# A change to a kernel

A Trainium2 kernel in Tile for eight cores. Each change is traced through the code before it is run; then its result is given, and at the end why.

## The inputs

From the reference program:

~~~python
kernel_name = 'mk_adaln_d1_jaxref_r8_f36996'
_drawn_inputs = setup_float32
def setup_float32(seed: int=0):
    np.random.seed(seed)
    _w = jnp.asarray
    def _L0_attn_setup():
        import jax, jax.numpy as jnp
        import numpy as np
        NH = 16
        key = jax.random.key(0)
        ks = jax.random.split(key, 5)
        B, T, D = (2, 256, 256)
        scale = 0.02
        return {'x': jax.random.normal(ks[0], (B, T, D), dtype=jnp.float32), 'Wq': jax.random.normal(ks[1], (D, D), dtype=jnp.float32) * scale, 'Wk': jax.random.normal(ks[2], (D, D), dtype=jnp.float32) * scale, 'Wv': jax.random.normal(ks[3], (D, D), dtype=jnp.float32) * scale, 'Wo': jax.random.normal(ks[4], (D, D), dtype=jnp.float32) * scale}
    _L0_attn_in = _L0_attn_setup()
    def _L0_ffn_setup():
        import jax, jax.numpy as jnp
        import numpy as np
        TOP_K = 2
        key = jax.random.key(0)
        ks = jax.random.split(key, 5)
        B, S, D, F, E = (2, 128, 256, 512, 8)
        scale_in = 1.0 / np.sqrt(D)
        scale_f = 1.0 / np.sqrt(F)
        return {'hidden_states': jax.random.normal(ks[0], (B, S, D), dtype=jnp.float32), 'gate_w': jax.random.normal(ks[1], (D, E), dtype=jnp.float32) * scale_in, 'w1': jax.random.normal(ks[2], (E, D, F), dtype=jnp.float32) * scale_in, 'w3': jax.random.normal(ks[3], (E, D, F), dtype=jnp.float32) * scale_in, 'w2': jax.random.normal(ks[4], (E, F, D), dtype=jnp.float32) * scale_f}
    _L0_ffn_in = _L0_ffn_setup()
    _L0_c = _w((lambda *s: np.random.randn(*s).astype(np.float32) * 0.05)(4, 256))
    _L0_wmod = _w((lambda *s: np.random.randn(*s).astype(np.float32) * 0.05)(256, 6 * 256) * 256 ** (-0.5))
    _d = {'L0_attn_x': _L0_attn_in['x'], 'L0_attn_Wq': _L0_attn_in['Wq'], 'L0_attn_Wk': _L0_attn_in['Wk'], 'L0_attn_Wv': _L0_attn_in['Wv'], 'L0_attn_Wo': _L0_attn_in['Wo'], 'L0_ffn_gate_w': _L0_ffn_in['gate_w'], 'L0_ffn_w1': _L0_ffn_in['w1'], 'L0_ffn_w3': _L0_ffn_in['w3'], 'L0_ffn_w2': _L0_ffn_in['w2'], 'L0_c': _L0_c, 'L0_wmod': _L0_wmod}
    _x0 = _d['L0_attn_x']
    _d['L0_attn_x'] = jax.random.normal(jax.random.fold_in(jax.random.key(0), 1), (4, 512, 256), dtype=_x0.dtype)
    del _x0
    return _d
def setup_float32(seed=0):
    import zlib
    import numpy as np
    out = dict(_drawn_inputs(seed))
    spreads = {}
    factors = {'L0_attn_Wq': 8.0, 'L0_attn_Wk': 8.0, 'L0_attn_Wv': 8.0, 'L0_attn_Wo': 8.0}
    for name, (base, spread) in spreads.items():
        noise = np.random.default_rng([zlib.crc32(name.encode()), seed]).standard_normal(out[name].shape)
        drawn = base * np.exp(spread * noise) if base else spread * noise
        out[name] = jnp.asarray(drawn.astype(out[name].dtype))
    for name, factor in factors.items():
        out[name] = (out[name] * factor).astype(out[name].dtype)
    return out
def setup_inputs():
    return {k: jnp.asarray(v).astype(jnp.bfloat16) for k, v in setup_float32(0).items()}
~~~

## The kernel

This version passes the check below. Lines that stand in the diff are not repeated here, as marked.

~~~python
import numpy as np
import ml_dtypes
import concourse.bass as bass
from concourse import mybir
F32 = mybir.dt.float32
BF16 = mybir.dt.bfloat16
ACT = mybir.ActivationFunctionType
ALU = mybir.AluOpType
AX = mybir.AxisListType
NE = 8
def input_shard_spec():
    return {
        "L0_attn_x": (("core_a", "core_b"), None, None),
        "L0_c": (("core_a", "core_b"), None),
    }
def kernel(tc, ins, outs):
    nc = tc.nc
    x, c = ins["L0_attn_x"], ins["L0_c"]
    wq, wk, wv, wo = (ins["L0_attn_W" + n] for n in "qkvo")
    gw, w1, w3, w2 = (ins["L0_ffn_" + n] for n in ("gate_w", "w1", "w3", "w2"))
    wmod = ins["L0_wmod"]
    out = outs[0]
    p = np.arange(128)
    k32 = np.arange(32)
    cb = np.zeros((128, 456), np.float32)
    cb[:, 0:128] = np.eye(128)
    cb[:, 128:136] = np.arange(8)[None, :]
# ... lines 28 to 41 stand in the diff
        cf[h, :, 0] = 0.25 * even
        cf[h, :, 1] = 0.25 * (1 - even)
        cf[h, :, 2] = h
        cf[h, :, 3] = 1 - h
        cf[h, :, 4] = -30000.0 * (1 - h)
        cf[h, :, 5] = -30000.0 * h
    cft = nc.inline_tensor(cf.reshape(256, 6), name="const_f")
    pid = nc.sync.partition_id()
    h = nc.sync.snap(pid % 2)
# ... lines 51 to 66 stand in the diff
        wm = sb.tile([128, 2, 1536], BF16, name="wm")
        gws = sb.tile([128, 2, 8], BF16, name="gws")
        xr = x[0]
# ... lines 70 to 87 stand in the diff
            b = sb.tile([128, 2, 512], BF16, name=f"w3_{e}")
            d = sb.tile([128, 4, 256], BF16, name=f"w2_{e}")
            nc.sync.dma_start(out=a[:], in_=w1[e].rearrange("(k p) f -> p k f", p=128))
            nc.sync.dma_start(out=b[:], in_=w3[e].rearrange("(k p) f -> p k f", p=128))
            nc.sync.dma_start(out=d[:], in_=w2[e].rearrange("(k p) f -> p k f", p=128))
            w1s.append(a); w3s.append(b); w2s.append(d)
        ident = cbs[:, 0:128]
# ... lines 95 to 100 stand in the diff
        nc.vector.tensor_scalar(th[:], th[:], 0.5, 0.5, ALU.mult, ALU.add)
        nc.vector.tensor_tensor(sc[:], th[:], cT[:], ALU.mult)
        modp = pb([128, 12])
        mod = sb.tile([128, 12], F32, name="mod")
        def mod_cols(js):
            for j in js:
                for k in range(2):
                    nc.tensor.matmul(modp[:, j:j + 1], lhsT=wm[:, k, j * 128:(j + 1) * 128],
                                     rhs=sc[:, k:k + 1], start=(k == 0), stop=(k == 1))
        mod_cols(range(4))
        nc.vector.tensor_copy(mod[:, 0:2], modp[:, 0:2])
        nc.vector.tensor_scalar(mod[:, 2:4], modp[:, 2:4], 1.0, None, ALU.add)
        wT = sb.tile([128, 4, 2, 256], BF16, name="wT")
        def wtrans(w, src):
            t = pb([128, 2, 256], BF16)
            for k in range(2):
# ... lines 117 to 123 stand in the diff
        mhalf = sb.tile([128, 4], F32, name="mhalf")
        nc.gpsimd.memset(mhalf[:], -0.5)
        xn = sb.tile([128, 4, 256], BF16, name="xn")
        hT = sb.tile([128, 2, 512], BF16, name="hT")
        def rstd(dst, var, n):
            t = wkp.tile([128, n], F32, name="rt", tag=f"rt{n}")
            nc.vector.tensor_scalar(t[:], var, 1e-5, None, ALU.add)
            nc.gpsimd.tensor_tensor(dst, t[:], mhalf[:, 0:n], ALU.pow)
        for i in range(4):
            nc.vector.bn_stats(st[:, i, :], xb[:, i, :])
            nc.vector.bn_aggr(mv[:, i, :], st[:, i, :])
# ... lines 135 to 150 stand in the diff
        Vx = sb.tile([128, 2, 272], BF16, name="Vx")
        nc.gpsimd.memset(Va[:], 1.0)
# ... lines 153 to 263 stand in the diff
            nc.vector.tensor_tensor(mm[:, 2], mpd[:, cc, :, 1, :], mpa[:, cc], ALU.max)
            nc.vector.scalar_tensor_tensor(mm[:, 0], mpx[:, cc], cfs[:, 4:5], mpd[:, cc, :, 0, :], ALU.add, ALU.max)
            nc.vector.scalar_tensor_tensor(f(mm[:, 1]), f(mpx[:, cc]), cfs[:, 5:6], f(mm[:, 2]), ALU.add, ALU.max)
            nc.vector.tensor_scalar(f(mm[:, 2]), f(mm[:, 0]), cfs[:, 2:3], None, ALU.mult)
            nc.vector.scalar_tensor_tensor(f(mm[:, 2]), f(mm[:, 1]), cfs[:, 3:4], f(mm[:, 2]), ALU.mult, ALU.add)
            nc.vector.tensor_copy(mt[:, cc, :, :, 0:2], mm[:])
            t = pb([128, 3, 128], BF16)
# ... lines 271 to 337 stand in the diff
        def norm(cc):
            den = wkp.tile([128, 16], F32, name="den", tag="den")
            Ov = Os[cc][:].rearrange("p (s h d) -> p s h d", s=2, h=8)
            dv = den[:].rearrange("p (s h) -> p s h", s=2)
            nc.vector.reciprocal(dv, Ov[:, :, :, 16])
            for sl in range(2):
                nc.vector.tensor_tensor(zz[:, sl, cc * 128:(cc + 1) * 128].rearrange("p (h d) -> p h d", h=8),
                                        Ov[:, sl, :, 0:16], dv[:, sl].unsqueeze(2).to_broadcast([128, 8, 16]), ALU.mult)
        Vf = [Va[:, i].rearrange("p h d -> p (h d)") for i in range(4)]
        x2 = sb.tile([128, 2, 256], F32, name="x2")
        mine = sb.tile([128, 2, 256], BF16, name="mine")
        def finish_attn(s):
            z = zz[:, s]
            zT = wkp.tile([128, 2, 128], BF16, name="zT", tag="zT")
            t = pb([128, 2, 128], BF16)
            for k in range(2):
                nc.tensor.transpose(t[:, k, :], z[:, k * 128:(k + 1) * 128], ident)
            nc.vector.tensor_copy(zT[:], t[:])
            ap = pb([128, 256])
            for k in range(2):
                nc.tensor.matmul(ap[:], lhsT=zT[:, k, :], rhs=wT[:, 3, k, :], start=(k == 0), stop=(k == 1))
            nc.vector.tensor_tensor(x2[:, s, :], ap[:], xb[:, 2 * s, :], ALU.add)
        def ln2_gate(s):
            st2 = wkp.tile([128, 6], F32, name="st2", tag="st2")
            mv2 = wkp.tile([128, 2], F32, name="mv2", tag="mv2")
            rs2 = wkp.tile([128, 1], F32, name="rs2", tag="rs2")
            xn2 = wkp.tile([128, 256], BF16, name="xn2", tag="xn2")
            h2 = wkp.tile([128, 2, 128], BF16, name="h2", tag="h2")
            nc.vector.bn_stats(st2[:], x2[:, s, :])
            nc.vector.bn_aggr(mv2[:], st2[:])
            rstd(rs2[:], mv2[:, 1:2], 1)
            nc.vector.tensor_scalar(xn2[:], x2[:, s, :], mv2[:, 0:1], rs2[:], ALU.subtract, ALU.mult)
            t = pb([128, 2, 128], BF16)
            for k in range(2):
                nc.tensor.transpose(t[:, k, :], xn2[:, k * 128:(k + 1) * 128], ident)
            for k in range(2):
                nc.vector.tensor_scalar(h2[:, k, :], t[:, k, :], mod[:, 8 + k:9 + k], mod[:, 6 + k:7 + k],
                                        ALU.mult, ALU.add)
            lp = pb([128, 8])
            for k in range(2):
                nc.tensor.matmul(lp[:], lhsT=h2[:, k, :], rhs=gws[:, k, :], start=(k == 0), stop=(k == 1))
            lg = wkp.tile([128, 8], F32, name="lg", tag="lg")
            m8 = wkp.tile([128, 8], F32, name="m8", tag="m8")
            i8 = wkp.tile([128, 8], mybir.dt.uint32, name="i8", tag="i8")
            i8f = wkp.tile([128, 8], F32, name="i8f", tag="i8f")
            ex = wkp.tile([128, 8], F32, name="ex", tag="ex")
            dn = wkp.tile([128, 8], F32, name="dn", tag="dn")
            sm = wkp.tile([128, 1], F32, name="sm", tag="sm")
            nm = wkp.tile([128, 1], F32, name="nm", tag="nm")
            oh = wkp.tile([128, 2, 8], BF16, name="oh", tag="oh")
            sel = wkp.tile([128, 8], BF16, name="sel", tag="sel")
            posm = wkp.tile([128, 8], BF16, name="posm", tag="posm")
            cmb = wkp.tile([128, 8], BF16, name="cmb", tag="cmb")
            G = wkp.tile([128, 8, 64], BF16, name="G", tag="G", bufs=2)
            GW = wkp.tile([128, 8, 64], BF16, name="GW", tag="GW", bufs=2)
            nc.vector.tensor_copy(lg[:], lp[:])
            nc.vector.max(m8[:], lg[:])
            nc.vector.max_index(i8[:], m8[:], lg[:])
            nc.vector.tensor_copy(i8f[:], i8[:])
            for j in range(2):
                nc.vector.tensor_scalar(oh[:, j], iota8, i8f[:, j:j + 1], None, ALU.is_equal)
            nc.vector.tensor_tensor(sel[:], oh[:, 0], oh[:, 1], ALU.add)
            pp = pb([128, 8])
            nc.tensor.matmul(pp[:], lhsT=before, rhs=sel[:], start=True, stop=True)
            nc.vector.scalar_tensor_tensor(posm[:], pp[:], 1.0, sel[:], ALU.add, ALU.mult)
            nc.vector.tensor_tensor(G[:], iota64.unsqueeze(1).to_broadcast([128, 8, 64]),
                                    posm[:].unsqueeze(2).to_broadcast([128, 8, 64]), ALU.is_equal)
            nc.vector.tensor_scalar(nm[:], m8[:, 0:1], -0.5, None, ALU.mult)
            nc.scalar.activation(ex[:], m8[:], ACT.Tanh, bias=nm[:], scale=0.5)
            nc.vector.tensor_scalar(dn[:], ex[:], -1.0, 1.0, ALU.mult, ALU.add)
            nc.vector.reciprocal(dn[:], dn[:])
            nc.vector.scalar_tensor_tensor(ex[:], ex[:], 1.0, dn[:], ALU.add, ALU.mult)
            nc.vector.tensor_reduce(sm[:], ex[:], AX.X, ALU.add)
            nc.vector.reciprocal(sm[:], sm[:])
            nc.vector.tensor_scalar(ex[:, 0:2], ex[:, 0:2], sm[:], None, ALU.mult)
            nc.vector.tensor_scalar(cmb[:], oh[:, 0], ex[:, 0:1], None, ALU.mult)
            nc.vector.scalar_tensor_tensor(cmb[:], oh[:, 1], ex[:, 1:2], cmb[:], ALU.mult, ALU.add)
            nc.gpsimd.tensor_tensor(GW[:], G[:], cmb[:].unsqueeze(2).to_broadcast([128, 8, 64]), ALU.mult)
            return xn2, G, GW
        def ffn(s, xn2, G, GW):
            X = wkp.tile([128, 2, 512], BF16, name="X", tag="X", bufs=2)
# ... lines 419 to 429 stand in the diff
            nc.vector.tensor_copy(GT[:], gt[:])
            hids = []
            ys = []
            def down(pr):
                yp = pb([128, 256])
                for f in range(4):
                    for i in range(2):
                        nc.tensor.matmul(yp[64 * i:64 * i + 64, :], lhsT=hids[pr][:, i, f, :],
                                         rhs=w2s[2 * pr + i][:, f, :], start=(f == 0), stop=(f == 3),
                                         tile_position=(0, 64 * i), skip_group_check=True)
                y = wkp.tile([128, 256], BF16, name="y", tag="y", bufs=4)
# ... lines 441 to 458 stand in the diff
            down(3)
            acc = pb([128, 256])
# ... lines 461 to 494 stand in the diff
        r1 = ln2_gate(1)
        ffn(0, *r0)
        ffn(1, *r1)
        every = sb.tile([128, 8, 512], BF16, name="every")
        with tc.collective(replica_groups=[list(range(8))], shared_outs=[every[:]], sems=1) as cc:
            (recv,) = cc.sems
            cc.remote_dma_broadcast_einops(every[:], mine[:].rearrange("p s d -> p (s d)"), remote_sem=recv,
                                           repeat="R p f -> S p R f")
            cc.wait_inc(recv, 16, acquire=[every[:]])
        ev = every[:].rearrange("p (b h) (s d) -> p b h s d", h=2, s=2)
        for hh in range(2):
            for s in range(2):
                r0 = hh * 128 if s == 0 else (3 - hh) * 128
                nc.sync.dma_start(out=out[:, r0:r0 + 128, :].rearrange("b p d -> p b d"), in_=ev[:, :, hh, s, :])
~~~

## The check

Each version is built for the chip and then run in the instruction-level simulator with its race detector on. The run must end, and the outputs must be finite and agree with the reference within bounds. A version can fail by a data race, a semaphore race, a deadlock, NaN or inf, wrong values, a read of memory that it has not written, or a refusal by the build. The simulator fills memory that was never written with NaN and refuses most reads of bytes that still belong to an earlier tile. Tile gives a tile its slot at its first write; tiles of one tag take their slots in the order in which the code first writes them, while other ready work may be reordered; a deadlock over slots is found when the kernel is built.

## Change 1, to the kernel above

~~~diff
--- before.py
+++ after.py
@@ -28,14 +28,19 @@
     cb[:, 136:264] = (p[:, None] < p[None, :])
     cb[:, 264:328] = np.arange(1, 65)[None, :]
     cbt = nc.inline_tensor(cb.astype(ml_dtypes.bfloat16), name="const_bf")
-    ce = np.zeros((32, 14, 128), np.float32)
+    ce = np.zeros((32, 11, 128), np.float32)
     for g in range(4):
         ce[:, g, :] = (p[None, :] == 32 * g + k32[:, None])
-        ce[:, 4 + g, :] = np.where(p[None, :] > 32 * g + k32[:, None], -30000.0, 0.0)
-        ce[:, 8 + g, :] = np.where(p[None, :] < 32 * g + k32[:, None], -30000.0, 0.0)
-    ce[0, 12, :] = -1.0
-    ce[1, 13, :] = -1.0
-    cet = nc.inline_tensor(np.tile(ce.reshape(32, 14 * 128), (4, 1)).astype(ml_dtypes.bfloat16), name="const_mask")
+        ce[g, 4, :] = (p // 32 == g)
+        ce[g, 5, :] = np.where(p >= 32 * (g + 1), -30000.0, 0.0)
+    ce[:, 6, 0:32] = np.where(k32[None, :] > k32[:, None], -30000.0, 0.0)
+    ce[:, 6, 32:64] = np.where(k32[None, :] < k32[:, None], -30000.0, 0.0)
+    for par in range(2):
+        ce[par, 7 + par, :] = -1.0
+        ce[par, 9 + par, :] = -1.0
+        for g in range(1, 4):
+            ce[2 + g, 9 + par, :] = (p // 32 == g)
+    cet = nc.inline_tensor(np.tile(ce.reshape(32, 11 * 128), (4, 1)).astype(ml_dtypes.bfloat16), name="const_mask")
     cf = np.zeros((2, 128, 6), np.float32)
     even = ((p // 16) % 2 == 0).astype(np.float32)
     for h in range(2):
@@ -51,16 +56,16 @@
     with (
         tc.sbuf_pool(name="sb", bufs=1) as sb,
         tc.sbuf_pool(name="wk", bufs=3) as wkp,
-        tc.psum_pool(name="psA", bufs=3) as psA,
+        tc.psum_pool(name="psA", bufs=6) as psA,
         tc.psum_pool(name="psB", bufs=2) as psB,
     ):
-        def pa(dt=F32, n=1024):
+        def pa(dt=F32, n=512):
             return psA.tile([128, n], dt, name="pa", tag="a")
         def pb(shape, dt=F32):
             return psB.tile(shape, dt, name="pb", tag="b")
         xb = sb.tile([128, 4, 256], BF16, name="xb")
         cbs = sb.tile([128, 456], BF16, name="cbs")
-        ces = sb.tile([128, 14, 128], BF16, name="ces")
+        ces = sb.tile([128, 11, 128], BF16, name="ces")
         cfs = sb.tile([128, 6], F32, name="cfs")
         wn = sb.tile([128, 4, 2, 256], BF16, name="wn")
         cT = sb.tile([128, 2], BF16, name="cT")
@@ -70,18 +75,18 @@
         offs = [h * 128, (1 - h) * 128, (3 - h) * 128, (2 - 2 * h) * 128]
         for i in range(4):
             nc.sync.dma_start(out=xb[:, i, :], in_=xr[bass.ds(offs[i], 128), :])
-        nc.gpsimd.dma_start(out=cT[:], in_=c[0, :].rearrange("(k p) -> p k", p=128))
-        nc.scalar.dma_start(out=cbs[:], in_=cbt[:, :])
+        wmr = wmod.rearrange("(k p) n -> p k n", p=128)
+        nc.scalar.dma_start(out=cT[:], in_=c[0, :].rearrange("(k p) -> p k", p=128))
         nc.scalar.dma_start(out=wn[:, 1], in_=wk.rearrange("(k p) i -> p k i", p=128))
         nc.scalar.dma_start(out=wn[:, 0], in_=wq.rearrange("(k p) i -> p k i", p=128))
+        nc.gpsimd.dma_start(out=cbs[:], in_=cbt[:, :])
+        nc.scalar.dma_start(out=wm[:, :, 0:512], in_=wmr[:, :, 0:512])
         nc.sync.dma_start(out=cfs[:], in_=cft[bass.ds(h * 128, 128), :])
-        wmr = wmod.rearrange("(k p) n -> p k n", p=128)
-        nc.scalar.dma_start(out=wm[:, :, 0:512], in_=wmr[:, :, 0:512])
-        nc.scalar.dma_start(out=wn[:, 2], in_=wv.rearrange("(k p) i -> p k i", p=128))
-        nc.scalar.dma_start(out=wn[:, 3], in_=wo.rearrange("(k p) i -> p k i", p=128))
+        nc.sync.dma_start(out=ces[:].rearrange("p a b -> p (a b)"), in_=cet[:, :])
+        nc.sync.dma_start(out=wn[:, 2], in_=wv.rearrange("(k p) i -> p k i", p=128))
+        nc.gpsimd.dma_start(out=gws[:], in_=gw.rearrange("(k p) e -> p k e", p=128))
         nc.sync.dma_start(out=wm[:, :, 512:1536], in_=wmr[:, :, 512:1536])
-        nc.scalar.dma_start(out=ces[:].rearrange("p a b -> p (a b)"), in_=cet[:, :])
-        nc.gpsimd.dma_start(out=gws[:], in_=gw.rearrange("(k p) e -> p k e", p=128))
+        nc.sync.dma_start(out=wn[:, 3], in_=wo.rearrange("(k p) i -> p k i", p=128))
         w1s, w3s, w2s = [], [], []
         for e in range(NE):
             a = sb.tile([128, 2, 512], BF16, name=f"w1_{e}")
@@ -95,6 +100,9 @@
         iota8 = cbs[:, 128:136]
         before = cbs[:, 136:264]
         iota64 = cbs[:, 264:328]
+        warm = sb.tile([128, 1], F32, name="warm")
+        nc.gpsimd.memset(warm[:], 0.0)
+        nc.scalar.activation(warm[:], warm[:], ACT.Tanh)
         th = sb.tile([128, 2], F32, name="th")
         sc = sb.tile([128, 2], BF16, name="sc")
         nc.scalar.activation(th[:], cT[:], ACT.Tanh, scale=0.5)
@@ -117,7 +125,7 @@
                 for oc in range(2):
                     nc.tensor.transpose(t[:, k, oc * 128:(oc + 1) * 128],
                                         src[:, oc, k * 128:(k + 1) * 128], ident)
-            nc.vector.tensor_copy(wT[:, w], t[:])
+            nc.scalar.copy(wT[:, w], t[:])
         st = sb.tile([128, 4, 6], F32, name="st")
         mv = sb.tile([128, 4, 2], F32, name="mv")
         rs = sb.tile([128, 4], F32, name="rs")
@@ -135,16 +143,20 @@
         for w in (1, 0):
             wtrans(w, wn[:, w])
         rstd(rs[:], mv[:, :, 1], 4)
-        tp = pa(BF16).rearrange("p (k t) -> p k t", k=2)
+        nmr = sb.tile([128, 4], F32, name="nmr")
+        nc.vector.scalar_tensor_tensor(nmr[:], mv[:, :, 0], -1.0, rs[:], ALU.mult, ALU.mult)
+        tps = [pa(BF16, 512) for _ in range(2)]
         for i in range(4):
-            nc.vector.tensor_scalar(xn[:, i, :], xb[:, i, :], mv[:, i, 0:1], rs[:, i:i + 1],
-                                    ALU.subtract, ALU.mult)
-            for k in range(2):
-                nc.tensor.transpose(tp[:, k, i * 128:(i + 1) * 128], xn[:, i, k * 128:(k + 1) * 128], ident)
-        for k in range(2):
-            nc.vector.tensor_scalar(hT[:, k, :], tp[:, k, :], mod[:, 2 + k:3 + k], mod[:, k:k + 1],
-                                    ALU.mult, ALU.add)
-        wtrans(2, wn[:, 2])
+            if i % 2 == 0:
+                nc.vector.tensor_scalar(xn[:, i, :], xb[:, i, :], mv[:, i, 0:1], rs[:, i:i + 1],
+                                        ALU.subtract, ALU.mult)
+            else:
+                nc.scalar.activation(xn[:, i, :], xb[:, i, :], ACT.Identity, scale=rs[:, i:i + 1],
+                                     bias=nmr[:, i:i + 1])
+            for k in range(2):
+                nc.tensor.transpose(tps[k][:, i * 128:(i + 1) * 128], xn[:, i, k * 128:(k + 1) * 128], ident)
+        nc.vector.tensor_scalar(hT[:, 0, :], tps[0][:], mod[:, 2:3], mod[:, 0:1], ALU.mult, ALU.add)
+        nc.scalar.activation(hT[:, 1, :], tps[1][:], ACT.Identity, scale=mod[:, 3:4], bias=mod[:, 1:2])
         KT = sb.tile([128, 2, 512], BF16, name="KT")
         Qm = sb.tile([128, 2, 2, 3, 128], BF16, name="Qm")
         Va = sb.tile([128, 4, 16, 17], BF16, name="Va")
@@ -153,111 +165,164 @@
         mt = sb.tile([128, 2, 3, 4, 32], BF16, name="mt")
         mT = sb.tile([128, 2, 3, 128], BF16, name="mT")
         nc.gpsimd.memset(mt[:], 0.0)
-        for cc in range(2):
-            kq = pa()
-            kp = kq[:, 0:512]
-            qp = kq[:, 512:768].rearrange("p (s t) -> p s t", s=2)
-            for k in range(2):
-                nc.tensor.matmul(kp, lhsT=wT[:, 1, k, cc * 128:(cc + 1) * 128], rhs=hT[:, k, :],
-                                 start=(k == 0), stop=(k == 1))
+        for g in range(1, 4):
+            nc.gpsimd.memset(mt[0:32 * g, :, :, :, 2 + g], -30000.0)
+        def qkproj(cc):
+            kp = pa()
+            qp = pa()[:, 0:256].rearrange("p (s t) -> p s t", s=2)
             for k in range(2):
                 nc.tensor.matmul(qp, lhsT=wT[:, 0, k, cc * 128:(cc + 1) * 128],
                                  rhs=hT[:, k, :].rearrange("p (a b t) -> p a b t", a=2, b=2)[:, :, 0],
                                  start=(k == 0), stop=(k == 1))
-            nc.scalar.copy(KT[:, cc], kp)
-            for par in range(2):
-                nc.vector.tensor_scalar(Qm[:, par, cc, 0:2, :], qp, cfs[:, par:par + 1], None, ALU.mult)
+            nc.vector.tensor_scalar(Qm[:, 0, cc, 0:2, :], qp, cfs[:, 0:1], None, ALU.mult)
+            nc.scalar.activation(Qm[:, 1, cc, 0:2, :], qp, ACT.Copy, scale=cfs[:, 1:2])
+            for k in range(2):
+                nc.tensor.matmul(kp[:], lhsT=wT[:, 1, k, cc * 128:(cc + 1) * 128], rhs=hT[:, k, :],
+                                 start=(k == 0), stop=(k == 1))
+            nc.scalar.copy(KT[:, cc], kp[:])
             Qc = Qm[:, :, cc]
-            nc.vector.tensor_scalar(Qc[:, :, 2], Qc[:, :, 0], cfs[:, 2:3], None, ALU.mult)
+            nc.gpsimd.tensor_scalar(Qc[:, :, 2], Qc[:, :, 0], cfs[:, 2:3], None, ALU.mult)
             nc.vector.scalar_tensor_tensor(Qc[:, :, 2], Qc[:, :, 1], cfs[:, 3:4], Qc[:, :, 2], ALU.mult, ALU.add)
         def vproj():
-            vp = pa().rearrange("p (b o) -> p b o", b=4)
-            for i in range(4):
-                for k in range(2):
-                    nc.tensor.matmul(vp[:, i, :], lhsT=hT[:, k, i * 128:(i + 1) * 128], rhs=wT[:, 2, k, :],
-                                     start=(k == 0), stop=(k == 1))
-            nc.scalar.copy(Va[:, :, :, 0:16], vp.rearrange("p b (h d) -> p b h d", h=16))
+            wtrans(2, wn[:, 2])
+            for b2 in range(2):
+                vp = pa().rearrange("p (b o) -> p b o", b=2)
+                for i in range(2):
+                    for k in range(2):
+                        t0 = (2 * b2 + i) * 128
+                        nc.tensor.matmul(vp[:, i, :], lhsT=hT[:, k, t0:t0 + 128], rhs=wT[:, 2, k, :],
+                                         start=(k == 0), stop=(k == 1), skip_group_check=True)
+                nc.scalar.copy(Va[:, 2 * b2:2 * b2 + 2, :, 0:16], vp.rearrange("p b (h d) -> p b h d", h=16))
             for sl in range(2):
                 nc.gpsimd.tensor_scalar(Vx[:, sl, :], Va[:, 3].rearrange("p h d -> p (h d)"),
                                         cfs[:, 2 + sl:3 + sl], None, ALU.mult)
-        modp2 = pb([128, 12])
-        for j in range(4, 10):
-            for k in range(2):
-                nc.tensor.matmul(modp2[:, j:j + 1], lhsT=wm[:, k, j * 128:(j + 1) * 128],
-                                 rhs=sc[:, k:k + 1], start=(k == 0), stop=(k == 1))
-        nc.vector.tensor_copy(mod[:, 6:8], modp2[:, 6:8])
-        nc.vector.tensor_scalar(mod[:, 8:10], modp2[:, 8:10], 1.0, None, ALU.add)
         def clamp(dst, src, shape, nm):
             m = sb.tile(shape, F32, name=nm + "m")
             s = sb.tile(shape, F32, name=nm + "s")
             nc.vector.tensor_scalar(m[:], src, -0.25, -1.0, ALU.min, ALU.mult)
             nc.vector.scalar_tensor_tensor(m[:], src, 0.25, m[:], ALU.max, ALU.max)
-            nc.vector.tensor_scalar(s[:], src, 0.0, 2.0, ALU.is_ge, ALU.mult)
-            nc.vector.scalar_tensor_tensor(dst, s[:], -1.0, m[:], ALU.add, ALU.mult)
+            nc.gpsimd.tensor_scalar(s[:], src, 0.0, 2.0, ALU.is_ge, ALU.mult)
+            nc.gpsimd.tensor_scalar(s[:], s[:], -1.0, None, ALU.add)
+            nc.gpsimd.tensor_tensor(dst, s[:], m[:], ALU.mult)
         ga = sb.tile([128, 2], F32, name="ga")
-        clamp(ga[:], modp2[:, 4:6], [128, 2], "ga")
+        gb = sb.tile([128, 256], F32, name="gb")
         wog = sb.tile([128, 2, 256], BF16, name="wog")
-        for oc in range(2):
-            nc.vector.tensor_scalar(wog[:, oc, :], wn[:, 3, oc, :], ga[:, oc:oc + 1], None, ALU.mult)
-        wtrans(3, wog[:])
         scb = sb.tile([128, 2, 128], BF16, name="scb")
-        nc.vector.tensor_copy(scb[:], sc[:].unsqueeze(2).to_broadcast([128, 2, 128]))
-        gbp = pb([128, 256])
-        for k in range(2):
-            nc.tensor.matmul(gbp[:], lhsT=scb[:, k, :], rhs=wm[:, k, 1280:1536], start=(k == 0), stop=(k == 1))
-        gb = sb.tile([128, 256], F32, name="gb")
-        clamp(gb[:], gbp[:], [128, 256], "gb")
+        def mod_rest():
+            modp2 = pb([128, 12])
+            for j in range(4, 10):
+                for k in range(2):
+                    nc.tensor.matmul(modp2[:, j:j + 1], lhsT=wm[:, k, j * 128:(j + 1) * 128],
+                                     rhs=sc[:, k:k + 1], start=(k == 0), stop=(k == 1))
+            mr = sb.tile([128, 6], F32, name="mr")
+            nc.scalar.copy(mr[:], modp2[:, 4:10])
+            nc.gpsimd.tensor_copy(mod[:, 6:8], mr[:, 2:4])
+            nc.gpsimd.tensor_scalar(mod[:, 8:10], mr[:, 4:6], 1.0, None, ALU.add)
+            clamp(ga[:], mr[:, 0:2], [128, 2], "ga")
+            for oc in range(2):
+                nc.gpsimd.tensor_scalar(wog[:, oc, :], wn[:, 3, oc, :], ga[:, oc:oc + 1], None, ALU.mult)
+            wtrans(3, wog[:])
+            nc.gpsimd.tensor_copy(scb[:], sc[:].unsqueeze(2).to_broadcast([128, 2, 128]))
+            gbp = pb([128, 256])
+            for k in range(2):
+                nc.tensor.matmul(gbp[:], lhsT=scb[:, k, :], rhs=wm[:, k, 1280:1536], start=(k == 0), stop=(k == 1))
+            gbs = sb.tile([128, 256], F32, name="gbs")
+            nc.scalar.copy(gbs[:], gbp[:])
+            clamp(gb[:], gbs[:], [128, 256], "gb")
         mpa = sb.tile([128, 2, 4, 2], F32, name="mpa")
         mpd = sb.tile([128, 2, 4, 2, 2], F32, name="mpd")
         mpx = sb.tile([128, 2, 4, 2], F32, name="mpx")
         def kblk(r0, cc, kb, n=1):
             return KT[r0:r0 + 32, cc, kb * 128:(kb + n) * 128]
-        def two():
-            return [pa().rearrange("p (j n) -> p j n", j=2) for _ in range(2)]
-        def masks(ss, pass2):
-            for i, g in enumerate((3, 2, 1, 0) if pass2 else range(4)):
-                lo, hi = (0, 32 * g + 32) if pass2 else (32 * g, 128)
-                for rg in range(4):
+        def mmt(r0, o, l, r, st, sp):
+            return lambda: nc.tensor.matmul(o, lhsT=l, rhs=r, start=st, stop=sp, tile_position=(r0, 0),
+                                            skip_group_check=True)
+        def p1(kind, cc, rp):
+            mm = []
+            rgs = (2 * rp, 2 * rp + 1)
+            bk = {rg: pa() for rg in rgs}
+            def score(rg, par, c0, c1, slot, kb, st, sp):
+                r0 = 32 * rg
+                mm.append(mmt(r0, bk[rg][:, c0:c1], Qm[r0:r0 + 32, par, cc, slot, :],
+                              KT[r0:r0 + 32, cc, kb * 128:kb * 128 + c1 - c0], st, sp))
+            if kind == "a":
+                for par in range(2):
+                    for rg in rgs:
+                        score(rg, par, par * 256, par * 256 + 256, 1, 0, par == 0, True)
+            elif kind == "x":
+                for par in range(2):
+                    for rg in rgs:
+                        score(rg, par, par * 128, par * 128 + 128, 2, 3, par == 0, True)
+            else:
+                for rg in rgs:
                     r0 = 32 * rg
-                    o = ss[rg // 2][:, rg % 2].rearrange("p (c t) -> p c t", c=4)[:, :, lo:hi]
-                    m = ces[r0:r0 + 32, (8 if pass2 else 4) + g, lo:hi]
-                    nc.tensor.matmul(o, lhsT=ces[r0:r0 + 32, g, :], rhs=m.unsqueeze(1).to_broadcast([32, 4, hi - lo]),
-                                     start=(i == 0), stop=False, tile_position=(r0, 0), skip_group_check=True)
-        def p1a(cc):
-            ss = two()
+                    mm.append(mmt(r0, bk[rg][:].rearrange("p (c t) -> p c t", c=4), ces[r0:r0 + 32, 4, :],
+                                  ces[r0:r0 + 32, 5, :].unsqueeze(1).to_broadcast([32, 4, 128]), True, False))
+                for g in range(4):
+                    for rg in rgs:
+                        r0 = 32 * rg
+                        o = bk[rg][:].rearrange("p (c t) -> p c t", c=4)[:, :, 32 * g:32 * g + 32]
+                        mm.append(mmt(r0, o, ces[r0:r0 + 32, g, :],
+                                      ces[r0:r0 + 32, 6, 0:32].unsqueeze(1).to_broadcast([32, 4, 32]), False, False))
+                for sl in range(2):
+                    for par in range(2):
+                        for rg in rgs:
+                            c0 = (sl * 2 + par) * 128
+                            score(rg, par, c0, c0 + 128, sl, 2 * sl, False, True)
+            def fin():
+                for rg in rgs:
+                    if kind == "a":
+                        d, n, q = mpa[:, cc, rg], 512, 2
+                    elif kind == "x":
+                        d, n, q = mpx[:, cc, rg], 256, 2
+                    else:
+                        d, n, q = mpd[:, cc, rg].rearrange("p a b -> p (a b)"), 512, 4
+                    nc.vector.tensor_reduce(d, bk[rg][:, 0:n].rearrange("p (q s) -> p q s", q=q), AX.X, ALU.max)
+            return mm, fin
+        Ps = {}
+        def p2(kind, cc, rp):
+            mm = []
+            rgs = (2 * rp, 2 * rp + 1)
+            bk = {rg: pa() for rg in rgs}
+            nb = 1 if kind == "x" else 2
+            for b2 in range(nb):
+                for rg in rgs:
+                    r0 = 32 * rg
+                    kb, sl = {"a": (b2, 1), "x": (3, 2), "d": (2 * b2, b2)}[kind]
+                    mm.append(mmt(r0, bk[rg][:, b2 * 256:b2 * 256 + 256], KT[r0:r0 + 32, cc, kb * 128:kb * 128 + 128],
+                                  Qm[r0:r0 + 32, :, cc, sl, :], b2 == 0, False))
+            if kind == "d":
+                for g in range(4):
+                    for rg in rgs:
+                        r0 = 32 * rg
+                        o = bk[rg][:].rearrange("p (c t) -> p c t", c=4)[:, :, 32 * g:32 * g + 32]
+                        mm.append(mmt(r0, o, ces[r0:r0 + 32, g, :],
+                                      ces[r0:r0 + 32, 6, 32:64].unsqueeze(1).to_broadcast([32, 4, 32]), False, False))
             for par in range(2):
-                for rg in range(4):
+                for rg in rgs:
                     r0 = 32 * rg
-                    nc.tensor.matmul(ss[rg // 2][:, rg % 2, par * 256:(par + 1) * 256],
-                                     lhsT=Qm[r0:r0 + 32, par, cc, 1, :], rhs=kblk(r0, cc, 0, 2),
-                                     start=(par == 0), stop=True, tile_position=(r0, 0), skip_group_check=True)
-            for i in range(2):
-                nc.vector.tensor_reduce(mpa[:, cc, 2 * i:2 * i + 2], ss[i].rearrange("p j (q s) -> p j q s", q=2),
-                                        AX.X, ALU.max)
-        def p1d(cc):
-            ss = two()
-            masks(ss, False)
-            for sl in range(2):
-                for par in range(2):
-                    for rg in range(4):
-                        r0 = 32 * rg
-                        nc.tensor.matmul(ss[rg // 2][:, rg % 2, (sl * 2 + par) * 128:(sl * 2 + par + 1) * 128],
-                                         lhsT=Qm[r0:r0 + 32, par, cc, sl, :], rhs=kblk(r0, cc, 2 * sl),
-                                         start=False, stop=True, tile_position=(r0, 0), skip_group_check=True)
-            for i in range(2):
-                nc.vector.tensor_reduce(mpd[:, cc, 2 * i:2 * i + 2].rearrange("p a b c -> p a (b c)"),
-                                        ss[i].rearrange("p j (q s) -> p j q s", q=4), AX.X, ALU.max)
-        def p1x(cc):
-            ss = two()
-            for par in range(2):
-                for rg in range(4):
-                    r0 = 32 * rg
-                    nc.tensor.matmul(ss[rg // 2][:, rg % 2, par * 128:(par + 1) * 128],
-                                     lhsT=Qm[r0:r0 + 32, par, cc, 2, :], rhs=kblk(r0, cc, 3),
-                                     start=(par == 0), stop=True, tile_position=(r0, 0), skip_group_check=True)
-            for i in range(2):
-                nc.vector.tensor_reduce(mpx[:, cc, 2 * i:2 * i + 2],
-                                        ss[i][:, :, 0:256].rearrange("p j (q s) -> p j q s", q=2), AX.X, ALU.max)
+                    o = bk[rg][:, 0:nb * 256].rearrange("p (a b t) -> p a b t", a=nb, b=2)[:, :, par]
+                    if kind == "d":
+                        l, r = ces[r0:r0 + 32, 9 + par, :], mT[r0:r0 + 32, cc, 0:2, :]
+                    elif kind == "a":
+                        l, r = ces[r0:r0 + 32, 7 + par, :], mT[r0:r0 + 32, cc, 1, :].unsqueeze(1).to_broadcast([32, 2, 128])
+                    else:
+                        l, r = ces[r0:r0 + 32, 7 + par, :], mT[r0:r0 + 32, cc, 2:3, :]
+                    mm.append(mmt(r0, o, l, r, False, True))
+            def fin():
+                for rg in rgs:
+                    P = wkp.tile([128, nb * 256], BF16, name="P" + kind, tag="P" + kind, bufs=8)
+                    nc.scalar.activation(P[:], bk[rg][:, 0:nb * 256], ACT.Exp)
+                    Ps[kind, cc, rg] = P
+            return mm, fin
+        def run(*units):
+            n = max(len(u[0]) for u in units)
+            for i in range(n):
+                for u in units:
+                    for m in u[0][i * len(u[0]) // n:(i + 1) * len(u[0]) // n]:
+                        m()
+            for u in units:
+                u[1]()
         def combine(cc):
             mm = wkp.tile([128, 3, 4, 2], F32, name="mm", tag="mm")
             f = lambda t: t.rearrange("p a b -> p (a b)")
@@ -271,67 +336,14 @@
             for sl in range(3):
                 nc.tensor.transpose(t[:, sl], mt[:, cc, sl].rearrange("p g x -> p (g x)"), ident)
             nc.scalar.copy(mT[:, cc], t[:])
-        def exps(ss, n, tag):
-            Ps = []
-            for s in ss:
-                P = wkp.tile([128, 2, n], BF16, name="P" + tag, tag="P" + tag, bufs=4)
-                nc.scalar.activation(P[:], s[:, :, 0:n], ACT.Exp)
-                Ps.append(P)
-            return Ps
-        def p2a(cc):
-            ss = two()
-            for kb in range(2):
-                for rg in range(4):
-                    r0 = 32 * rg
-                    nc.tensor.matmul(ss[rg // 2][:, rg % 2, kb * 256:(kb + 1) * 256], lhsT=kblk(r0, cc, kb),
-                                     rhs=Qm[r0:r0 + 32, :, cc, 1, :], start=(kb == 0), stop=False,
-                                     tile_position=(r0, 0), skip_group_check=True)
-            for par in range(2):
-                for rg in range(4):
-                    r0 = 32 * rg
-                    o = ss[rg // 2][:, rg % 2].rearrange("p (a b t) -> p a b t", a=2, b=2)[:, :, par]
-                    nc.tensor.matmul(o, lhsT=ces[r0:r0 + 32, 12 + par, :],
-                                     rhs=mT[r0:r0 + 32, cc, 1, :].unsqueeze(1).to_broadcast([32, 2, 128]),
-                                     start=False, stop=True, tile_position=(r0, 0), skip_group_check=True)
-            return exps(ss, 512, "a")
-        def p2d(cc):
-            ss = two()
-            masks(ss, True)
-            for sl in range(2):
-                for rg in range(4):
-                    r0 = 32 * rg
-                    nc.tensor.matmul(ss[rg // 2][:, rg % 2, sl * 256:(sl + 1) * 256], lhsT=kblk(r0, cc, 2 * sl),
-                                     rhs=Qm[r0:r0 + 32, :, cc, sl, :], start=False, stop=False,
-                                     tile_position=(r0, 0), skip_group_check=True)
-            for par in range(2):
-                for rg in range(4):
-                    r0 = 32 * rg
-                    o = ss[rg // 2][:, rg % 2].rearrange("p (a b t) -> p a b t", a=2, b=2)[:, :, par]
-                    nc.tensor.matmul(o, lhsT=ces[r0:r0 + 32, 12 + par, :], rhs=mT[r0:r0 + 32, cc, 0:2, :],
-                                     start=False, stop=True, tile_position=(r0, 0), skip_group_check=True)
-            return exps(ss, 512, "a")
-        def p2x(cc):
-            ss = two()
-            for rg in range(4):
-                r0 = 32 * rg
-                nc.tensor.matmul(ss[rg // 2][:, rg % 2, 0:256], lhsT=kblk(r0, cc, 3),
-                                 rhs=Qm[r0:r0 + 32, :, cc, 2, :], start=True, stop=False,
-                                 tile_position=(r0, 0), skip_group_check=True)
-            for par in range(2):
-                for rg in range(4):
-                    r0 = 32 * rg
-                    nc.tensor.matmul(ss[rg // 2][:, rg % 2, par * 128:(par + 1) * 128], lhsT=ces[r0:r0 + 32, 12 + par, :],
-                                     rhs=mT[r0:r0 + 32, cc, 2, :], start=False, stop=True,
-                                     tile_position=(r0, 0), skip_group_check=True)
-            return exps(ss, 256, "x")
         Os = {}
-        def pv(Ps, cc, col, sl, V, first, last):
+        def pv(kind, cc, col, sl, V, first, last):
             for rg in range(4):
                 for par in range(2):
                     hd = cc * 8 + rg * 2 + par
                     o = sl * 136 + (rg * 2 + par) * 17
                     n0 = (col * 2 + par) * 128
-                    nc.tensor.matmul(Os[cc][:, o:o + 17], lhsT=Ps[rg // 2][:, rg % 2, n0:n0 + 128],
+                    nc.tensor.matmul(Os[cc][:, o:o + 17], lhsT=Ps[kind, cc, rg][:, n0:n0 + 128],
                                      rhs=V[:, hd * 17:(hd + 1) * 17], start=first and rg == 0 and par == 0,
                                      stop=last, skip_group_check=True)
         zz = sb.tile([128, 2, 256], BF16, name="zz")
@@ -419,11 +431,11 @@
             Gf = G[:].rearrange("p e c -> p (e c)")
             GWf = GW[:].rearrange("p e c -> p (e c)")
             GT = wkp.tile([128, 4, 128], BF16, name="GT", tag="GT", bufs=2)
-            xg = pa().rearrange("p (k n) -> p k n", k=2)
-            for k in range(2):
-                nc.tensor.matmul(xg[:, k], lhsT=xn2[:, k * 128:(k + 1) * 128], rhs=Gf, start=True, stop=True)
-            nc.vector.tensor_scalar(X[:, 0], xg[:, 0], mod[:, 8:9], mod[:, 6:7], ALU.mult, ALU.add)
-            nc.scalar.activation(X[:, 1], xg[:, 1], ACT.Identity, scale=mod[:, 9:10], bias=mod[:, 7:8])
+            xg = [pa() for _ in range(2)]
+            for k in range(2):
+                nc.tensor.matmul(xg[k][:], lhsT=xn2[:, k * 128:(k + 1) * 128], rhs=Gf, start=True, stop=True)
+            nc.vector.tensor_scalar(X[:, 0], xg[0][:], mod[:, 8:9], mod[:, 6:7], ALU.mult, ALU.add)
+            nc.scalar.activation(X[:, 1], xg[1][:], ACT.Identity, scale=mod[:, 9:10], bias=mod[:, 7:8])
             gt = pb([128, 4, 128], BF16)
             for pr in range(4):
                 nc.tensor.transpose(gt[:, pr], GWf[:, pr * 128:(pr + 1) * 128], ident)
@@ -441,18 +453,19 @@
                 nc.vector.tensor_tensor(y[:], yp[:], gb[:], ALU.mult)
                 ys.append(y)
             for pr in range(4):
-                gu = pa().rearrange("p (e w f c) -> p e w f c", e=2, w=2, f=4)
+                hid = wkp.tile([128, 2, 4, 64], BF16, name="hid", tag="hid")
                 for i in range(2):
                     e = 2 * pr + i
+                    gu = pa().rearrange("p (w f c) -> p w f c", w=2, f=4)
                     for w, ws in ((0, w1s[e]), (1, w3s[e])):
                         for f in range(4):
                             for k in range(2):
-                                nc.tensor.matmul(gu[:, i, w, f], lhsT=ws[:, k, f * 128:(f + 1) * 128],
-                                                 rhs=X[:, k, e * 64:(e + 1) * 64], start=(k == 0), stop=(k == 1))
-                sg = wkp.tile([128, 2, 4, 64], BF16, name="sg", tag="sg")
-                hid = wkp.tile([128, 2, 4, 64], BF16, name="hid", tag="hid")
-                nc.scalar.activation(sg[:], gu[:, :, 0], ACT.Silu)
-                nc.vector.tensor_tensor(hid[:], gu[:, :, 1], sg[:], ALU.mult)
+                                nc.tensor.matmul(gu[:, w, f], lhsT=ws[:, k, f * 128:(f + 1) * 128],
+                                                 rhs=X[:, k, e * 64:(e + 1) * 64], start=(k == 0), stop=(k == 1),
+                                                 skip_group_check=True)
+                    sg = wkp.tile([128, 4, 64], BF16, name="sg", tag="sg")
+                    nc.scalar.activation(sg[:], gu[:, 0], ACT.Silu)
+                    nc.vector.tensor_tensor(hid[:, i], gu[:, 1], sg[:], ALU.mult)
                 hids.append(hid)
                 if pr >= 1:
                     down(pr - 1)
@@ -461,34 +474,40 @@
             for pr in range(4):
                 nc.tensor.matmul(acc[:], lhsT=GT[:, pr], rhs=ys[pr][:], start=(pr == 0), stop=(pr == 3))
             nc.vector.tensor_tensor(mine[:, s, :], acc[:], x2[:, s, :], ALU.add)
-        p1a(0)
-        p1d(0)
-        p1x(0)
+        qkproj(0)
+        run(p1("a", 0, 0), p1("a", 0, 1))
+        qkproj(1)
+        run(p1("d", 0, 0), p1("d", 0, 1))
+        run(p1("x", 0, 0), p1("x", 0, 1))
         vproj()
         combine(0)
-        P = {}
-        p1a(1)
-        P["a0"] = p2a(0)
-        p1d(1)
-        P["d0"] = p2d(0)
-        p1x(1)
-        P["x0"] = p2x(0)
+        run(p1("a", 1, 0), p2("a", 0, 1))
+        run(p1("a", 1, 1), p2("a", 0, 0))
+        run(p1("d", 1, 0), p2("d", 0, 1))
+        Os[0] = pb([128, 272])
+        pv("a", 0, 0, 1, Vf[0], True, False)
+        pv("a", 0, 1, 1, Vf[1], False, False)
+        run(p1("d", 1, 1), p2("d", 0, 0))
+        run(p1("x", 1, 0), p2("x", 0, 1))
+        run(p1("x", 1, 1), p2("x", 0, 0))
         combine(1)
-        def allpv(cc):
-            Os[cc] = pb([128, 272])
-            a, d, xx = P["a%d" % cc], P["d%d" % cc], P["x%d" % cc]
-            pv(a, cc, 0, 1, Vf[0], True, False)
-            pv(a, cc, 1, 1, Vf[1], False, False)
-            pv(d, cc, 0, 0, Vf[0], False, False)
-            pv(d, cc, 1, 1, Vf[2], False, False)
-            pv(xx, cc, 0, 0, Vx[:, 0, :], False, True)
-            pv(xx, cc, 0, 1, Vx[:, 1, :], False, True)
-            norm(cc)
-        P["d1"] = p2d(1)
-        allpv(0)
-        P["x1"] = p2x(1)
-        P["a1"] = p2a(1)
-        allpv(1)
+        pv("d", 0, 0, 0, Vf[0], False, False)
+        pv("d", 0, 1, 1, Vf[2], False, False)
+        pv("x", 0, 0, 0, Vx[:, 0, :], False, True)
+        pv("x", 0, 0, 1, Vx[:, 1, :], False, True)
+        norm(0)
+        mod_rest()
+        run(p2("a", 1, 0), p2("a", 1, 1))
+        run(p2("d", 1, 0), p2("d", 1, 1))
+        run(p2("x", 1, 0), p2("x", 1, 1))
+        Os[1] = pb([128, 272])
+        pv("a", 1, 0, 1, Vf[0], True, False)
+        pv("a", 1, 1, 1, Vf[1], False, False)
+        pv("d", 1, 0, 0, Vf[0], False, False)
+        pv("d", 1, 1, 1, Vf[2], False, False)
+        pv("x", 1, 0, 0, Vx[:, 0, :], False, True)
+        pv("x", 1, 0, 1, Vx[:, 1, :], False, True)
+        norm(1)
         finish_attn(0)
         r0 = ln2_gate(0)
         finish_attn(1)
~~~

### Trace

1. Hunks in the diff's order.
- Constants: `ce` goes from 14 to 11 planes; `ces` and `const_mask` shrink.
- Pools: `psA` has bufs=6 with one-bank tiles (tag "a"); `psB` stays at 2.
- DMAs: cT, cbs, ces, wn 2/3, wm and gws change queue or order.
- `warm` is added, and `wtrans` evacuates on ScalarE.
- LN: `nmr` is added, `tps` is two tiles, and ScalarE takes half of the work.
- `qkproj`/`vproj`: per-bank tiles; mt gets -30000 columns.
- `clamp` has GpSimd steps; `mod_rest` adds `mr`, `gbs` and a later gb.
- `p1`, `p2` and `run` replace the masks and pass functions; P tags are "Pa", "Px", "Pd", bufs=8.
- `pv` is indexed by rg; ffn uses one-bank xg and gu.
- The attention call order is rewritten.

2. PSUM space. `psA` holds 6 × [128,512] F32, which is 2048 bytes or one bank each. `psB` holds 2 banks. The total is 8 of 8. `pa(BF16, 512)` is padded to a bank. It fits.

3. Do the pass 1 masks still mean the same? Row g of plane 4 marks queries of block g, and row g of plane 5 is -30000 for keys p >= 32(g+1). For g=0 keys 32..127 are masked, for g=3 none. `ces[r0:r0+32, 6, 0:32]` masks column > row, and plane g places row k at partition 32g+k. This is the causal mask. The first matmul covers all 512 columns with start=True; the rest add.

4. Pass 2 puts keys on partitions and queries on columns. `mt[0:32 * g, :, :, :, 2 + g]` becomes, after the transpose, row 32rg+2+g of mT with -30000 for t < 32g. `ce[2 + g, 9 + par, :]` adds that to keys of block g. For g=1 that is row 3 with t<32, for g=3 row 5 with t<96. `combine` writes only `mt[:, cc, :, :, 0:2]`, so the constants survive. Kinds a and x use plane 7+par, where those rows have weight 0. Values hold.

5. Accumulation bits in `p2`: b2=0 has start=True on columns 0:256 and clears the whole bank's bits; b2=1 has start=False and overwrites columns 256:512, as the Trainium skill's PSUM page gives for clear bits. Later ones add. In `p1` "a", par=0 starts and par=1 lands on clear bits. Each bank `bk[rg]` receives only row tile 32rg, so two row tiles never write one bank; a reused bank has a reader in between.

6. `run` slices: p1 "d" has 2+8+8=18 closures and p2 "d" has 4+8+4=16. With n=18, i=0 takes 0:0 of the second, i=9 takes 8:8 and i=17 takes 15:16. All are issued. A run needs 4 psA tiles of 6, and each fin reads its banks, so the next run's first writes find slots.

7. P tiles: 4 per kind per cc, 8 in total against bufs=8. `pv("a", 0, ...)` comes after both p2("a",0,·) runs, and the d and x calls after theirs. n0=(col*2+par)*128 agrees with b2*256+par*128.

8. psB: t of `combine(0)`, Os[0], t of `combine(1)`. Os[0] holds one bank until `norm(0)`, and the other rotates. modp2, wtrans and gbp follow `norm(0)`. No cycle arises here.

9. qp is read by VectorE and ScalarE in one bank. Tile serializes two engines in one bank of a tensor. The gpsimd `tensor_scalar` on Qc is SBUF only. The `mr` slices 0:2, 2:4, 4:6 are columns 4:6, 6:8, 8:10 of modp2, all written.

10. New names in `mod_rest`. How does `sb` tell its tiles apart? The pool has bufs=1 and no tile in it passes a tag. The expert weights are allocated through the same variables a, b and d in a loop, with `name=f"w3_{e}"` and so on, and all stay live until ffn. Eight live tiles cannot share one buffer, so the tag of an untagged tile is its name. Two `sb` tiles of equal name therefore share one slot.

11. Is any name used twice? `gbs = sb.tile([128, 256], F32, name="gbs")` stands in `mod_rest`. Then `clamp(gb[:], gbs[:], [128, 256], "gb")` executes `s = sb.tile(shape, F32, name=nm + "s")`, and nm + "s" is "gbs". That is the same tag in a pool with one buffer. Before the change the source was `gbp[:]` in PSUM, so "gbs" occurred once. For ga the names are "gam", "gas" and source "mr": distinct.

12. Following slot "gbs". `nc.scalar.copy(gbs[:], gbp[:])` is the first write and takes the only slot. In clamp, the two VectorE instructions read src and write "gbm". Then `nc.gpsimd.tensor_scalar(s[:], src, 0.0, 2.0, ALU.is_ge, ALU.mult)` is the first write of the second "gbs", so it needs the slot. The first tile is released only after all its accessors, and this same instruction is one of them, through src. The slot waits for the instruction and the instruction waits for the slot. No reordering helps.

13. Could the source be released earlier, giving a stale read instead? The release depends on every accessor, so the cycle stands, and it shows up during scheduling at build.

14. Remaining places. In ffn, gu is 2*4*64=512 columns; each group closes before the next start clears bits. hid has bufs 3 with two live. xg's two banks are read by one engine each. `warm` is memset before it is read. Moved DMAs keep their destinations, and the element-wise cT load has 256 short runs, far below 65,535 per engine. Whether ACT.Copy accepts a pointer scale in the builder is something the Trainium skill does not say in full; it gives ACTIVATE pointer scales generally.

15. Weighing: masks, accumulation bits and psA/psB rotation hold as traced. The double "gbs" in a one-buffer pool is certain on every schedule and precedes any simulation. The forecast is a slot deadlock found when the kernel is built.

Verdict before the run: it deadlocks (chance of passing: 4 in 100).

### Result

The version deadlocked.

~~~text
concourse.bass_interp.DeadlockException: Deadlock detected!
Tile gbs_675 (needed by I-678, InstTensorScalarPtr from kernel.py::204) is waiting for a slot of tag 'gbs' (without tag= or offset=, a tile's tag is its name) of pool 'sb' (bufs=1); all of that tag's slots are held by gbs_672.
Tile pb_1158 (needed by I-1159, InstMatmult from kernel.py::449) is waiting for a slot of tag 'b' of pool 'psB' (bufs=2); all of that tag's slots are held by pb_1054, pb_1106.
Tile hid_1241 (needed by I-1261, InstTensorTensor from kernel.py::468) is waiting for a slot of tag 'hid' (without tag= or offset=, a tile's tag is its name) of pool 'wk' (bufs=3); all of that tag's slots are held by hid_1065, hid_1117, hid_1200.
Tile sg_1331 (needed by I-1332, InstActivation from kernel.py::467) is waiting for a slot of tag 'sg' (without tag= or offset=, a tile's tag is its name) of pool 'wk' (bufs=3); all of that tag's slots are held by sg_1259, sg_1279, sg_1311.
If the tiles on a line above must be live at the same time, raise bufs= for their tag or give some of them another tag.
Core 0, ins I-679, InstTensorScalarPtr from kernel.py::205 deadlocked waiting for instruction I-678, InstTensorScalarPtr from kernel.py::204 to complete in instruction I-679
Core 0, ins I-680, InstTensorTensor from kernel.py::206 deadlocked waiting for instruction I-679, InstTensorScalarPtr from kernel.py::205 to complete in instruction I-680
Core 0, ins I-1064, InstTensorTensor from kernel.py::453 deadlocked waiting for instruction I-680, InstTensorTensor from kernel.py::206 to complete in instruction I-1064
Core 0, ins I-1116, InstTensorTensor from kernel.py::453 deadlocked waiting for instruction I-680, InstTensorTensor from kernel.py::206 to complete in instruction I-1116
Core 0, ins I-1116, InstTensorTensor from kernel.py::453 deadlocked waiting for instruction I-1064, InstTensorTensor from kernel.py::453 to start in instruction I-1116
[cut]
~~~

## Trying a fix

Steps 10 to 12 found this fault. The message's first line names it: gbs_675, needed by I-678 at kernel.py::204, waits for tag 'gbs' of pool 'sb' (bufs=1), held by gbs_672. The copy of `gbp` and `clamp`'s `s` share that name, so one needs another.

~~~diff
--- before.py
+++ after.py
@@ -227,7 +227,7 @@
             for k in range(2):
                 nc.tensor.matmul(gbp[:], lhsT=scb[:, k, :], rhs=wm[:, k, 1280:1536], start=(k == 0), stop=(k == 1))
-            gbs = sb.tile([128, 256], F32, name="gbs")
-            nc.scalar.copy(gbs[:], gbp[:])
-            clamp(gb[:], gbs[:], [128, 256], "gb")
+            gbr = sb.tile([128, 256], F32, name="gbr")
+            nc.scalar.copy(gbr[:], gbp[:])
+            clamp(gb[:], gbr[:], [128, 256], "gb")
         mpa = sb.tile([128, 2, 4, 2], F32, name="mpa")
         mpd = sb.tile([128, 2, 4, 2, 2], F32, name="mpd")
~~~

The source becomes `gbr` and `clamp` makes `gbm` and `gbs`, three tags with one tile each, so I-678 no longer waits on its own input. The waits for 'b', 'hid' and 'sg' hang on `gb` through I-680 and I-1064 and should vanish. The new tag costs 1024 bytes per partition more than the shared slot. A second fault in the rewritten attention, such as wrong values or a tight SBUF total, could still have been hidden, but nothing printed points to one. Chance of passing: 85 in 100.

The patched version passed the check.

The run confirms that with `gbr` as the source's own name the kernel builds and passes the check, and that the waits on 'b', 'hid' and 'sg' are gone too; the patched version was not run on a chip. The patch cures the fault and adds no order. It gives up no part of the change, only 1024 bytes per partition for the second slot. No other place needs mending.

## Why change 1 failed

The rule that decides the case: an `sb` tile without `tag=` takes its name as its tag, and `bufs=1` gives each tag one slot. An instruction that first writes one tile of such a one-slot tag while it reads another tile of that tag can therefore never start. The rule comes from how the pool hands out and releases slots. Before the change, `clamp` read `gbp` directly, a tile of `psB`, so its own two `sb` tiles had no namesake.

On a chip. The build stops while the instructions are being ordered, so no program exists and nothing reaches a chip.

The trace in hindsight. Right outcome by the right cause. Steps 10 to 12 decided it, and the message confirms step 10's inference about untagged tiles.

Step 14's "hid has bufs 3 with two live" holds in program order, since `down(pr - 1)` directly follows `hids.append(hid)`. The three that the message shows held fit `yp` and `y` work stalled behind `gb`. The patched version leaves the counts of `hid`, `sg` and tag 'b' as they were and passes, so those waits were consequences.

Step 14's doubt about `ACT.Copy` with a pointer scale is settled for the check by the patched version, which keeps that line.

To carry over. When a change gives a helper a new named source tile in a one-buffer pool, expand the names the helper builds from its prefix and compare them with every untagged name in that pool, the argument's own included. Equal names are a fault only where the earlier tile is still used by the instruction that first writes the later one, or by one that must come after it.
